# A change to a kernel

A Trainium2 kernel in raw Bass. Each change is traced through the code before it is run; then its result is given, and at the end why.

## The inputs

The reference program's inputs, by name, type and shape:

~~~text
x: float32 [16, 512, 640]
ctx_2048: float32 [16, 512, 1024]
L0_xattn_to_q_w: float32 [640, 640]
L0_xattn_to_k_w: float32 [1024, 640]
L0_xattn_to_v_w: float32 [1024, 640]
L0_xattn_to_k_object_w: float32 [1024, 640]
L0_xattn_to_v_object_w: float32 [1024, 640]
L0_xattn_to_k_others_w: float32 [1024, 640]
L0_xattn_to_v_others_w: float32 [1024, 640]
L0_xattn_to_k_ip_w: float32 [1024, 640]
L0_xattn_to_v_ip_w: float32 [1024, 640]
L0_xattn_to_out_w: float32 [640, 640]
L0_xattn_to_out_b: float32 [640]
~~~

## The kernel

This version passes the check below. Parts that the changes do not touch are left out, as marked.

~~~python
from contextlib import ExitStack
import concourse.bass as bass
from concourse import mybir
ALU = mybir.AluOpType
ACT = mybir.ActivationFunctionType
AX_X = mybir.AxisListType.X
F32 = mybir.dt.float32
F32R = mybir.dt.float32r
BF16 = mybir.dt.bfloat16
BATCH = 16
TOK = 512
CH = 640
CTX = 1024
HD = 32
P = 128
QC = CH // P
CC = CTX // P
HPU = P // HD
N_TXT, N_OBJ, N_OTH = 77, 4, 4
SMALL = N_TXT + N_OBJ + N_OTH
N_IP = TOK - SMALL
REST = P - SMALL
GROUPS = 4
SCALE = float(HD) ** -0.5
HI, LO = 0, 1
PASSES = ((HI, HI), (HI, LO), (LO, HI))
# ... lines 27 to 34 left out
RUN_IP = RUN_REST + N_REST_RUNS
RUNS = RUN_IP + BATCH
RAW = 4
# ... lines 38 to 40 left out
def wait(eng, sem, value):
    if isinstance(value, int) and value <= 0:
        return
    eng.wait_ge(sem, value)
def project_context(nc, d):
    with ExitStack() as ctx:
        def sb(name, shape, dt):
            return ctx.enter_context(nc.sbuf_tensor(name, shape, dt))
        def sem(name):
            return ctx.enter_context(nc.semaphore(name))
# ... lines 51 to 55 left out
        k_ps = ctx.enter_context(nc.psum_tensor("k_ps", [P, 2, 512], F32))
        v_ps = ctx.enter_context(nc.psum_tensor("v_ps", [P, 2, 2, 512], F32))
        raw_in = [sem(f"raw_in{r}") for r in range(RAW)]
# ... lines 59 to 97 left out
        PER_TURN = 2
        TURNS = (BATCH - PER_TURN) // PER_TURN
        D_PIECE, D_K, D_V = PER_TURN * CC, PER_TURN * QC, PER_TURN * len(tiles(RUN_IP))
        def ctx_src(run0, i, n):
            g, rows = group_of(run0), slice(n * P, (n + 1) * P)
# ... lines 103 to 106 left out
            if g == "rest":
                return d["ctxT_rest"][rows, (run0 - RUN_REST) * width(run0):(run0 - RUN_REST + 1) * width(run0)]
            return d[f"ctxT_{g}"][rows, :]
# ... lines 110 to 119 left out
        def _(sp):
            def load(k0, i, src):
                wait(sp, piece_lo, k0 - RAW + 1 + D_PIECE * i)
                sp.dma_start(raw[:, k0 % RAW, 0:src.shape[-1]], src).then_inc(raw_in[k0 % RAW], 16)
            def load_w(name):
                for n in range(CC):
                    load(CC * LOT[("w", name)] + n, 0, d[name][n * P:(n + 1) * P, :])
            load_w("k_txt")
            for n in range(CC):
                load(CC * LOT[("c", 0)] + n, 0, ctx_src(0, 0, n))
            load_w("v_txt")
            def store_k(run0, i, m):
                k0, g, n = k_base[run0] + m, group_of(run0), width(run0)
                wait(sp, k_lo, k0 + 1 + D_K * i)
                for part in (HI, LO):
                    rows = slice(m * P, (m + 1) * P)
                    if g == "ip":
                        dst = d["kT"][run0 - RUN_IP + PER_TURN * i, part, rows, SMALL:TOK]
                        src = k_out[:, k0 % 2, part, 1:n]
                    else:
                        at, size = {"txt": (0, N_TXT), "obj": (N_TXT, N_OBJ), "oth": (N_TXT + N_OBJ, N_OTH)}[g]
                        b0 = TXT_B * run0 if g == "txt" else 0
                        dst = d["kT"][b0:b0 + n // size, part, rows, at:at + size].rearrange("b p t -> p b t")
                        src = k_out[:, k0 % 2, part, 0:n].rearrange("p (b t) -> p b t", t=size)
                    sp.dma_start(dst, src.bitcast(F32)).then_inc(k_stored[k0 % 2], 16)
            def store_v(run0, i, t):
                v0, g, (a, rows) = v_base[run0] + t, group_of(run0), tiles(run0)[t]
                if g == "ip":
                    dst = d["v_ip_rows"][run0 - RUN_IP + PER_TURN * i, t * P:(t + 1) * P, :]
                else:
                    a += {"txt": run0, "rest": run0 - RUN_REST}.get(g, 0) * width(run0)
                    dst = d[f"v_{g}_rows"][a:a + rows, :]
                wait(sp, v_sb, v0 + 1 + D_V * i)
                sp.dma_start(dst, v_out[0:rows, v0 % 2, :]).then_inc(v_stored[v0 % 2], 16)
            def one_run(run0, i):
                blocks = k_blocks(run0)
                for n in range(CC):
                    if run0 < RUNS - 1:
                        load(CC * LOT[("c", run0 + 1)] + n, i, ctx_src(run0 + 1, i, n))
                    if n < blocks:
                        store_k(run0, i, n)
                    elif n - blocks < len(tiles(run0)):
                        store_v(run0, i, n - blocks)
                for name, _, after in W_ORDER:
                    if after == run0:
                        load_w(name)
            in_turns(sp, one_run)
            for r in range(2):
                sp.wait_ge(k_stored[r], 32 * ((k_base[RUNS] - r + 1) // 2))
                sp.wait_ge(v_stored[r], 16 * ((v_base[RUNS] - r + 1) // 2))
        @block.scalar
        def _(act):
            def split_hi(k0, i, dst, n):
                wait(act, raw_in[k0 % RAW], 16 * (k0 // RAW + 1) + 16 * (D_PIECE // RAW) * i)
                nc.scalar.activation(dst, raw[:, k0 % RAW, 0:n], ACT.Copy).then_inc(piece_hi, 1)
            def split_ctx(run0, i, n):
                if n == 0:
                    wait(act, v_acc, v_base[max(run0 - 1, 0)] + D_V * i)
                split_hi(CC * LOT[("c", run0)] + n, i, c[:, run0 % 2, HI, n, 0:width(run0)], width(run0))
            def split_w(name, after):
                wait(act, v_acc, v_base[after + 1])
                for n in range(CC):
                    split_hi(CC * LOT[("w", name)] + n, 0, w[:, SLOT[name], HI, n, :], CH)
# ... lines 183 to 186 left out
            def keep_k(run0, i, m):
# ... lines 188 to 190 left out
                nc.scalar.activation(k_out[:, k0 % 2, HI, 0:n], k_ps[:, k0 % 2, 0:n], ACT.Copy).then_inc(k_hi, 1)
            def keep_v(run0, i, t):
                v0, rows = v_base[run0] + t, tiles(run0)[t][1]
                wait(act, v_acc, v0 + 1 + D_V * i)
                wait(act, v_stored[v0 % 2], 16 * (v0 // 2) + 8 * D_V * i)
                nc.scalar.activation(v_out[0:rows, v0 % 2, :].rearrange("p (a n) -> p a n", a=2),
                                     v_ps[0:rows, v0 % 2, :, 0:CH // 2], ACT.Copy).then_inc(v_sb, 1)
            def one_run(run0, i):
                blocks = k_blocks(run0)
                for n in range(CC):
# ... lines 201 to 204 left out
                    elif n - blocks < len(tiles(run0)):
                        keep_v(run0, i, n - blocks)
                for name, _, after in W_ORDER:
# ... lines 208 to 211 left out
        def _(dve):
            def split_lo(k0, i, hi, lo, n):
                wait(dve, piece_hi, k0 + 1 + D_PIECE * i)
                nc.vector.tensor_tensor(lo, raw[:, k0 % RAW, 0:n], hi.bitcast(F32), ALU.subtract).then_inc(piece_lo, 1)
            def split_ctx(run0, i, n):
                b, wd = run0 % 2, width(run0)
                split_lo(CC * LOT[("c", run0)] + n, i, c[:, b, HI, n, 0:wd], c[:, b, LO, n, 0:wd], wd)
            def split_w(name):
                s = SLOT[name]
                for n in range(CC):
                    split_lo(CC * LOT[("w", name)] + n, 0, w[:, s, HI, n, :], w[:, s, LO, n, :], CH)
# ... lines 223 to 226 left out
            def keep_k(run0, i, m):
                k0, n = k_base[run0] + m, width(run0)
                wait(dve, k_hi, k0 + 1 + D_K * i)
                nc.vector.tensor_tensor(k_out[:, k0 % 2, LO, 0:n], k_ps[:, k0 % 2, 0:n],
                                        k_out[:, k0 % 2, HI, 0:n].bitcast(F32), ALU.subtract).then_inc(k_lo, 1)
            def one_run(run0, i):
# ... lines 233 to 237 left out
                for name, _, after in W_ORDER:
# ... lines 239 to 242 left out
        def _(pe):
            def one_run(run0, i):
                g, n, b = group_of(run0), width(run0), run0 % 2
                wg = "ip" if g == "rest" else g
                wait(pe, piece_lo, ready(run0) + D_PIECE * i)
                for m in range(k_blocks(run0)):
                    k0, s = k_base[run0] + m, SLOT[f"k_{wg}"]
                    wait(pe, k_lo, k0 - 1 + D_K * i)
                    for q in range(CC):
                        for z, (pw, px) in enumerate(PASSES):
                            last = nc.tensor.matmul(k_ps[:, k0 % 2, 0:n], w[:, s, pw, q, m * P:(m + 1) * P],
                                                    c[:, b, px, q, 0:n], start=(q == 0 and z == 0),
                                                    stop=(q == CC - 1 and z == len(PASSES) - 1))
                    last.then_inc(k_acc, 1)
                s = SLOT[f"v_{wg}"]
                for t, (a, rows) in enumerate(tiles(run0)):
                    v0 = v_base[run0] + t
                    wait(pe, v_sb, v0 - 1 + D_V * i)
                    for half in range(2):
                        for q in range(CC):
                            for z, (px, pw) in enumerate(PASSES):
                                last = nc.tensor.matmul(
                                    v_ps[0:rows, v0 % 2, half, 0:CH // 2], c[:, b, px, q, a:a + rows],
                                    w[:, s, pw, q, half * (CH // 2):(half + 1) * (CH // 2)],
                                    start=(q == 0 and z == 0), stop=(q == CC - 1 and z == len(PASSES) - 1))
                    last.then_inc(v_acc, 1)
# ... lines 269 to 288 stand in the diff
            return ctx.enter_context(nc.sbuf_tensor(name, shape, dt))
        def psum(name, shape):
            return ctx.enter_context(nc.psum_tensor(name, shape, F32))
        def sem(name):
# ... lines 293 to 316 stand in the diff
        st_ps = psum("st_ps", [P, 2, 512])
        o_ps = psum("o_ps", [P, 512])
        m_ps = psum("m_ps", [P, 512])
        const_in = sem("const_in")
        raw_in = [sem(f"raw2_in{r}") for r in range(XR)]
        x_hi, x_lo = sem("x_hi"), sem("x_lo")
        rows_set = sem("rows_set")
        q_acc, q_hi, q_lo = sem("q_acc"), sem("q_hi"), sem("q_lo")
        q_packed = [sem(f"q_packed{r}") for r in range(RING)]
        k_packed = [sem(f"k_packed{r}") for r in range(RING)]
        v_in = [sem(f"v_in{r}") for r in range(RING)]
        s_done = sem("s_done")
        s_max = sem("s_max")
        s_exp = sem("s_exp")
        row_max = sem("row_max")
        sm_sub = sem("sm_sub")
        sm_exp = sem("sm_exp")
        sm_sum = sem("sm_sum")
        ln_done = sem("ln_done")
        lse_step = sem("lse_step")
        lse_t = sem("lse_t")
        lse_sb = sem("lse_sb")
        lse_packed = [sem(f"lse_packed{r}") for r in range(RING)]
        st_done = sem("st_done")
        p_done = sem("p_done")
        pv_done = sem("pv_done")
# ... lines 343 to 350 stand in the diff
            return k // RING + 1 + (LOOP // RING) * i
        def batch(k, i):
# ... lines 353 to 359 stand in the diff
            for m in range(PRELUDE):
                slot(m, 0)
# ... lines 362 to 375 stand in the diff
        @block.sync
# ... lines 377 to 402 stand in the diff
                    sp.dma_start(vt[row:row + n, r, 0, :], d[f"v_{g}_rows"][bass.ds(b * n, n), cols]).then_inc(v_in[r], 16)
# ... lines 404 to 438 stand in the diff
            pe.wait_ge(rows_set, RING * HPU)
# ... lines 440 to 446 stand in the diff
                    t = t0 + z
                    last = nc.tensor.matmul(s_ps[:, n % 2, z, :], qpack[0:ROWS_S, u % RING, j, t * P:(t + 1) * P],
                                            kpack[0:ROWS_S, u % RING, j, :], start=True, stop=True)
                last.then_inc(s_done, 1)
            def scores_t(u, items, i):
                r = u % RING
                if items[0] == 0:
                    wait(pe, lse_packed[r], 16 * use(u, i))
                for x in items:
                    kt, j = x // HPU, x % HPU
                    wait(pe, p_done, count(ITEMS, u, i, x - 1))
                    nc.tensor.matmul(st_ps[:, x % 2, :], kpack[0:ROWS_ST, r, j, kt * P:(kt + 1) * P],
                                     qpack[0:ROWS_ST, r, j, :], start=True, stop=True).then_inc(st_done, 1)
            def values(u, kt, i):
                r = u % RING
                if kt == 0:
                    wait(pe, v_in[r], 16 * 5 * use(u, i))
                    wait(pe, o_lo, count(1, u, i))
# ... lines 465 to 475 stand in the diff
                    c, (pw, px) = n // len(PASSES), PASSES[n % len(PASSES)]
                    last = nc.tensor.matmul(m_ps[:, :], wq[:, pw, c, cols], xs[:, px, c, :], start=(n == 0),
                                            stop=(n == QC * len(PASSES) - 1))
                if products[-1] == QC * len(PASSES) - 1:
# ... lines 480 to 501 stand in the diff
                    if there(u, i):
                        scores(u, p, i)
                    u, items = items_at(m, k)
# ... lines 505 to 519 stand in the diff
            in_slots(pe, slot)
        @block.scalar
        def _(act):
            def split_hi(n, i, dst, width):
# ... lines 524 to 551 stand in the diff
                wait(act, lse_step, count(3, u, i))
# ... lines 553 to 681 stand in the diff
           "wq": "to_q_w", "wo": "to_out_w"}
def build(nc, d):
    project_context(nc, d)
    attend(nc, d)
def kernel(**inputs):
    import numpy as _np
    import concourse.bacc as _bacc
    from concourse import mybir as _mybir
    from concourse.bass_utils import run_bass_kernel_spmd as _run
    x, context = _np.asarray(inputs["x"]), _np.asarray(inputs["ctx_2048"])
    host = {"xT": x.transpose(0, 2, 1), "ctxT": context.transpose(0, 2, 1)}
    by_channel = context.transpose(2, 0, 1)
    at = 0
    for g, n in (("txt", N_TXT), ("obj", N_OBJ), ("oth", N_OTH), ("rest", REST)):
        host[f"ctxT_{g}"] = by_channel[:, :, at:at + n].reshape(CTX, BATCH * n)
# ... lines 697 to 702 stand in the diff
    for g in range(GROUPS):
        rows[[g, GROUPS + g], bounds[g]:bounds[g + 1]] = 1
    host["group_rows"] = rows
    host["ident"] = _np.eye(P, dtype=_np.float32)
    nc = _bacc.Bacc("TRN2", target_bir_lowering=False, num_devices=1)
    arrays, d = {}, {}
    for name, a in host.items():
        arrays[f"in_{name}"] = _np.ascontiguousarray(a)
        d[name] = nc.dram_tensor(f"in_{name}", a.shape, F32, kind="ExternalInput").ap()
    d["kT"] = nc.dram_tensor("kT", (BATCH, 2, CH, TOK), F32, kind="Internal").ap()
    for g, n in (("txt", N_TXT), ("obj", N_OBJ), ("oth", N_OTH), ("rest", REST)):
        d[f"v_{g}_rows"] = nc.dram_tensor(f"v_{g}_rows", (BATCH * n, CH), F32, kind="Internal").ap()
    d["v_ip_rows"] = nc.dram_tensor("v_ip_rows", (BATCH, TOK - P, CH), F32, kind="Internal").ap()
    d["yT"] = nc.dram_tensor("out_yT", (BATCH, CH, TOK), F32, kind="ExternalOutput").ap()
    build(nc, d)
    r = _run(nc, [arrays], core_ids=[0])
    return _np.ascontiguousarray(r.results[0]["out_yT"].transpose(0, 2, 1))
~~~

## The check

Each version is built for the chip and then run in the instruction-level simulator with its race detector on. The run must end, and the outputs must be finite and agree with the reference within bounds. A version can fail by a data race, a semaphore race, a deadlock, NaN or inf, wrong values, a read of memory that it has not written, or a refusal by the build. The simulator fills memory that was never written with NaN and refuses most reads of bytes that still belong to an earlier tile.

## Change 1, to the kernel above

~~~diff
--- before.py
+++ after.py
@@ -269,20 +269,25 @@
             in_turns(pe, one_run)
 UNITS = BATCH * QC
 RING = 3
-LOOP = RING * QC
+LOOP = 2 * RING * QC
 STEPS = 8
 QT = TOK // P
 KT = TOK // P
 PAIRS = HPU * QT // 2
 ITEMS = HPU * KT
-PR = 8
-XR = 3
+PR = 6
+XR = 5
+HR = 2 * QC
+W_COLS = CH // 2
 ROWS_S = 3 * HD
 ROWS_ST = ROWS_S + 2 * GROUPS
 BLOCKS = ((HI, HI), (LO, HI), (HI, LO))
 IP = GROUPS - 1
-Y_STEPS = range(2, 2 + QC)
-LAST_LAG = 5
+PARTS = ((0, HPU // 2), (HPU // 2, HPU))
+PAIRS_UPTO = [2 * to for _, to in PARTS]
+Q_PRODUCTS = {6: (0, 4), 7: (4, 10)}
+Y_LAG = 9
+Y_PRODUCTS = {2: (0, 4), 3: (4, 8), 4: (8, 12), 5: (12, 15)}
 def attend(nc, d):
     with ExitStack() as ctx:
         def sb(name, shape, dt):
@@ -293,24 +298,22 @@
             return ctx.enter_context(nc.semaphore(name))
         wq = sb("wq", [P, 2, QC, CH], F32R)
         wo = sb("wo", [P, 2, QC, CH], F32R)
-        xraw = sb("xraw", [P, XR, CH], F32)
+        xraw = sb("xraw", [P, XR, TOK], F32)
         xs = sb("xs", [P, 2, QC, TOK], F32R)
         q_out = sb("q_out", [P, 2, TOK], F32R)
         qpack = sb("qpack", [P, RING, HPU, TOK], F32R)
         kpack = sb("kpack", [P, RING, HPU, TOK], F32R)
-        group_rows = sb("group_rows", [P, TOK], F32)
         vt = sb("vt", [P, RING, KT, P], F32)
         small = sb("small", [P, HPU * QT, SMALL], F32)
-        negmax = sb("negmax", [P, RING, QT, GROUPS, HPU], F32)
-        sums = sb("sums", [P, RING, QT, GROUPS, HPU], F32)
-        logs = sb("logs", [P, QT, GROUPS, HPU], F32)
-        neglse = sb("neglse", [P, QT, GROUPS, HPU], F32)
-        neglse2 = sb("neglse2", [P, QT, 2, GROUPS, HPU], F32R)
+        negmax = sb("negmax", [P, RING, GROUPS, HPU, QT], F32)
+        sums = sb("sums", [P, RING, GROUPS, HPU, QT], F32)
+        logs = sb("logs", [P, GROUPS, HPU, QT], F32)
+        neglse = sb("neglse", [P, GROUPS, HPU, QT], F32)
+        neglse2 = sb("neglse2", [P, 2, GROUPS, HPU, QT], F32R)
         lse_rows = sb("lse_rows", [2 * GROUPS * HPU, TOK], F32R)
-        unused = sb("unused", [P, 2, 2, N_IP], BF16)
         probs = sb("probs", [P, PR, TOK], F32)
-        heads = sb("heads", [P, RING, 2, TOK], F32R)
-        acc = sb("acc", [P, QC, TOK], F32)
+        heads = sb("heads", [P, HR, 2, TOK], F32R)
+        out = sb("out", [P, RING, TOK], F32)
         ident = sb("ident", [P, P], F32)
         bias = sb("bias", [P, QC], F32)
         s_ps = psum("s_ps", [P, 2, 2, 512])
@@ -343,8 +346,8 @@
         o_hi, o_lo = sem("o_hi"), sem("o_lo")
         y_done = sem("y_done")
         y_added = sem("y_added")
-        res_in = [sem(f"res_in{c}") for c in range(QC)]
-        y_out = [sem(f"y_out{c}") for c in range(QC)]
+        res_in = [sem(f"res_in{r}") for r in range(RING)]
+        y_out = [sem(f"y_out{r}") for r in range(RING)]
         def count(per, k, i, more=0):
             return per * k + more + per * LOOP * i
         def use(k, i):
@@ -353,7 +356,7 @@
             return k // QC + (LOOP // QC) * i
         def there(k, i):
             return 0 <= k < UNITS if isinstance(i, int) else True
-        PRELUDE = LAST_LAG
+        PRELUDE = UNITS % LOOP + LOOP
         TURNS = (UNITS - PRELUDE) // LOOP
         assert PRELUDE + TURNS * LOOP == UNITS
         def in_slots(eng, slot):
@@ -362,14 +365,31 @@
             with eng.Fori(0, TURNS) as i:
                 for m in range(PRELUDE, PRELUDE + LOOP):
                     slot(m, i)
-            for m in range(UNITS, UNITS + LAST_LAG):
+            for m in range(UNITS, UNITS + Y_LAG):
                 slot(m, 0)
         def pair_at(m, k):
             return (m - 1, k - 6) if k >= 6 else (m - 2, k + 2)
         def items_at(m, k):
             u, at = (m - 3, k - 3) if k >= 3 else (m - 4, k + 5)
             return u, (2 * at, 2 * at + 1)
-        PIECES_W = 2 * QC
+        def small_groups(h):
+            s = small[:, QT * PARTS[h][0]:QT * PARTS[h][1], :]
+            return s[:, :, 0:N_TXT], s[:, :, N_TXT:SMALL].rearrange("p w (g n) -> p w g n", g=2)
+        def small_stats(tile, u, h):
+            s = tile[:, u % RING, :, PARTS[h][0]:PARTS[h][1], :].rearrange("p g j t -> p (j t) g")
+            return s[:, :, 0], s[:, :, 1:IP]
+        def over_keys(stats, n):
+            dims = len(stats.shape)
+            return stats.unsqueeze(dims).to_broadcast([*stats.shape, n])
+        small_rows = small[ROWS_S:ROWS_ST, :, :].rearrange("p w n -> p (w n)")[:, 0:TOK]
+        def weight_pieces():
+            n = 0
+            for z in range(2):
+                for c in range(QC):
+                    for at in range(0, CH, W_COLS):
+                        yield n, z, c, slice(at, at + W_COLS)
+                        n += 1
+        PIECES_W = 2 * QC * (CH // W_COLS)
         def piece(k, i, c):
             return PIECES_W + k + c
         block = ctx.enter_context(nc.Block())
@@ -377,26 +397,25 @@
         def _(sp):
             sp.dma_start(ident[:, :], d["ident"]).then_inc(const_in, 16)
             sp.dma_start(bias[:, :], d["bias"]).then_inc(const_in, 16)
-            sp.dma_start(group_rows[ROWS_S:ROWS_ST, :], d["group_rows"]).then_inc(const_in, 16)
+            sp.dma_start(small_rows, d["group_rows"]).then_inc(const_in, 16)
             def load(n, i, src):
                 wait(sp, x_lo, n - XR + 1 + LOOP * i)
                 sp.dma_start(xraw[:, n % XR, 0:src.shape[-1]], src).then_inc(raw_in[n % XR], 16)
-            for c in range(QC):
-                sp.dma_start(acc[:, c, :], d["xT"][0, c * P:(c + 1) * P, :]).then_inc(res_in[c], 16)
-            for z, name in enumerate(("wq", "wo")):
-                for c in range(QC):
-                    load(z * QC + c, 0, d[name][c * P:(c + 1) * P, :])
-            def pack(u, i):
+            for n, z, c, cols in weight_pieces():
+                load(n, 0, d[("wq", "wo")[z]][c * P:(c + 1) * P, cols])
+            def pack_keys(u, i):
                 r, b, cols = u % RING, batch(u, i), slice(u % QC * P, (u % QC + 1) * P)
                 wait(sp, st_done, count(ITEMS, u - RING + 1, i))
                 for n, (_, part) in enumerate(BLOCKS):
                     sp.dma_start(kpack[n * HD:(n + 1) * HD, r, :, :].bitcast(F32),
                                  d["kT"][b, part, cols, :].rearrange("(j c) t -> c j t", c=HD)).then_inc(k_packed[r], 16)
+            def pack_queries(u, i):
+                r = u % RING
                 wait(sp, q_lo, count(1, u, i, 1))
                 for n, (part, _) in enumerate(BLOCKS):
-                    for j in range(HPU):
-                        sp.dma_start(qpack[n * HD:(n + 1) * HD, r, j, :].bitcast(F32),
-                                     q_out[j * HD:(j + 1) * HD, part, :].bitcast(F32)).then_inc(q_packed[r], 16)
+                    sp.dma_start(qpack[n * HD:(n + 1) * HD, r, :, :].bitcast(F32), q_out[:, part, :].bitcast(F32)).then_inc(q_packed[r], 16)
+            def load_values(u, i):
+                r, b, cols = u % RING, batch(u, i), slice(u % QC * P, (u % QC + 1) * P)
                 wait(sp, pv_done, count(KT, u - RING + 1, i))
                 row = 0
                 for g, n in (("txt", N_TXT), ("obj", N_OBJ), ("oth", N_OTH), ("rest", REST)):
@@ -404,35 +423,63 @@
                     row += n
                 sp.dma_start(vt[:, r, 1:KT, :], d["v_ip_rows"][b, :, cols].rearrange("(t p) n -> p t n", p=P))\
                     .then_inc(v_in[r], 16)
+            def rows_of(w, i):
+                return batch(w, i), slice(w % QC * P, (w % QC + 1) * P)
             def slot(m, i):
                 if m % QC == 0 and there(m, i):
                     for c in range(QC):
                         load(piece(m, i, c), i, d["xT"][batch(m, i), c * P:(c + 1) * P, :])
+                w = m - Y_LAG - 1
+                if there(w, i):
+                    b, rows = rows_of(w, i)
+                    wait(sp, y_added, count(1, w, i, 1))
+                    sp.dma_start(d["yT"][b, rows, :], out[:, w % RING, :]).then_inc(y_out[w % RING], 16)
+                w = m - Y_LAG
+                if there(w, i):
+                    b, rows = rows_of(w, i)
+                    wait(sp, y_out[w % RING], 16 * (use(w, i) - 1))
+                    sp.dma_start(out[:, w % RING, :], d["xT"][b, rows, :]).then_inc(res_in[w % RING], 16)
+                if there(m - 2, i):
+                    load_values(m - 2, i)
                 u = m - 3
                 if there(u, i):
                     wait(sp, lse_sb, count(1, u, i, 1))
                     sp.dma_start(qpack[ROWS_S:ROWS_ST, u % RING, :, :].bitcast(F32), lse_rows[:, :].bitcast(F32)).then_inc(lse_packed[u % RING], 16)
                 if there(m - 1, i):
-                    pack(m - 1, i)
-                u = m - 5
-                if there(u, i) and u % QC == QC - 1:
-                    b = batch(u, i)
-                    for c in range(QC):
-                        wait(sp, y_added, count(QC, u, i, c + 1))
-                        sp.dma_start(d["yT"][b, c * P:(c + 1) * P, :], acc[:, c, :]).then_inc(y_out[c], 16)
-                    if m < UNITS + LAST_LAG - 1:
-                        for c in range(QC):
-                            wait(sp, y_out[c], 16 * (b + 1))
-                            sp.dma_start(acc[:, c, :], d["xT"][b + 1, c * P:(c + 1) * P, :]).then_inc(res_in[c], 16)
+                    pack_keys(m - 1, i)
+                    pack_queries(m - 1, i)
             in_slots(sp, slot)
-            for c in range(QC):
-                sp.wait_ge(y_out[c], 16 * BATCH)
+            w = UNITS - 1
+            b, rows = rows_of(w, 0)
+            sp.wait_ge(y_added, UNITS)
+            sp.dma_start(d["yT"][b, rows, :], out[:, w % RING, :]).then_inc(y_out[w % RING], 16)
+            for r in range(RING):
+                sp.wait_ge(y_out[r], 16 * len(range(r, UNITS, RING)))
         @block.gpsimd
         def _(pool):
             pool.wait_ge(const_in, 48)
             for r in range(RING):
                 for j in range(HPU):
-                    nc.gpsimd.tensor_copy(kpack[ROWS_S:ROWS_ST, r, j, :], group_rows[ROWS_S:ROWS_ST, :]).then_inc(rows_set, 1)
+                    nc.gpsimd.tensor_copy(kpack[ROWS_S:ROWS_ST, r, j, :], small_rows).then_inc(rows_set, 1)
+            def split_lo(n, i, hi, lo):
+                wait(pool, x_hi, n + 1 + LOOP * i)
+                nc.gpsimd.tensor_tensor(lo, xraw[:, n % XR, 0:TOK], hi.bitcast(F32), ALU.subtract).then_inc(x_lo, 1)
+            def less_max(u, i):
+                txt, two = small_groups(0)
+                m_txt, m_two = small_stats(negmax, u, 0)
+                wait(pool, row_max, count(4, u, i, 2))
+                nc.gpsimd.tensor_tensor(txt, txt, over_keys(m_txt, N_TXT), ALU.add).then_inc(sm_sub, 1)
+                nc.gpsimd.tensor_tensor(two, two, over_keys(m_two, N_OBJ), ALU.add).then_inc(sm_sub, 1)
+            def slot(m, i):
+                if m == 0:
+                    pool.wait_ge(x_lo, PIECES_W)
+                    pool.wait_ge(rows_set, RING * HPU)
+                for k in range(STEPS):
+                    if m % QC == 0 and k < QC and there(m, i):
+                        split_lo(piece(m, i, k), i, xs[:, HI, k, :], xs[:, LO, k, :])
+                    if k == 2 and there(m - 2, i):
+                        less_max(m - 2, i)
+            in_slots(pool, slot)
         @block.tensor
         def _(pe):
             pe.wait_ge(const_in, 48)
@@ -440,7 +487,7 @@
             def scores(u, p, i):
                 j, t0, n = p // 2, 2 * (p % 2), PAIRS * u + p
                 if p == 0:
-                    wait(pe, q_packed[u % RING], 16 * len(BLOCKS) * HPU * use(u, i))
+                    wait(pe, q_packed[u % RING], 16 * len(BLOCKS) * use(u, i))
                     wait(pe, k_packed[u % RING], 16 * len(BLOCKS) * use(u, i))
                 wait(pe, s_exp, count(PAIRS, u, i, p - 1))
                 for z in range(2):
@@ -465,11 +512,14 @@
                 wait(pe, p_done, count(ITEMS, u, i, HPU * (kt + 1)))
                 for j in range(HPU):
                     last = nc.tensor.matmul(o_ps[j * HD:(j + 1) * HD, :], vt[:, r, kt, j * HD:(j + 1) * HD],
-                                            probs[:, (HPU * kt + j) % PR, :], start=(kt == 0), stop=(kt == KT - 1))
+                                            probs[:, (ITEMS * u + HPU * kt + j) % PR, :], start=(kt == 0), stop=(kt == KT - 1))
                 last.then_inc(pv_done, 1)
             def queries(u, i, products):
                 if products[0] == 0:
-                    wait(pe, y_added, count(QC, u - 4, i))
+                    if there(u - Y_LAG, i):
+                        wait(pe, y_added, count(1, u - Y_LAG, i, 1))
+                    else:
+                        wait(pe, lse_sb, count(1, u - 2, i))
                     wait(pe, x_lo, piece(u // QC * QC, i, QC) + LOOP * i)
                 cols = slice(u % QC * P, (u % QC + 1) * P)
                 for n in products:
@@ -480,22 +530,28 @@
                     last.then_inc(q_acc, 1)
             def transpose_lse(u, i):
                 wait(pe, q_lo, count(1, u, i, 3) if there(u + 2, i) else UNITS)
+                if not there(u + 2, i):
+                    wait(pe, y_added, count(1, u + 3 - Y_LAG, i))
                 wait(pe, lse_step, count(3, u, i, 3))
                 for t in range(QT):
                     last = nc.tensor.transpose(m_ps[0:2 * GROUPS * HPU, t * P:(t + 1) * P],
-                                               neglse2[:, t, :, :, :].bitcast(F32).rearrange("p a g j -> p (a g j)"),
+                                               neglse2[:, :, :, :, t].bitcast(F32).rearrange("p a g j -> p (a g j)"),
                                                ident[:, :])
                 last.then_inc(lse_t, 1)
-            def output(u, i, c):
-                if c == 0:
-                    wait(pe, o_lo, count(1, u, i, 1))
-                    wait(pe, lse_sb, count(1, u, i, 3) if there(u + 2, i) else UNITS)
-                if c > 0 or not there(u + 2, i):
-                    wait(pe, y_added, count(QC, u, i, c))
-                for n, (pw, po) in enumerate(PASSES):
-                    last = nc.tensor.matmul(m_ps[:, :], wo[:, pw, u % QC, c * P:(c + 1) * P], heads[:, u % RING, po, :],
-                                            start=(n == 0), stop=(n == len(PASSES) - 1))
-                last.then_inc(y_done, 1)
+            def output(w, i, products):
+                if products[0] == 0:
+                    wait(pe, o_lo, count(1, w // QC * QC, i, QC))
+                    if there(w + Y_LAG - 3, i):
+                        wait(pe, lse_sb, count(1, w + Y_LAG - 3, i, 1))
+                    else:
+                        wait(pe, y_added, count(1, w, i))
+                cols = slice(w % QC * P, (w % QC + 1) * P)
+                for n in products:
+                    z, (pw, po) = n // len(PASSES), PASSES[n % len(PASSES)]
+                    last = nc.tensor.matmul(m_ps[:, :], wo[:, pw, z, cols], heads[:, (w // QC * QC + z) % HR, po, :],
+                                            start=(n == 0), stop=(n == QC * len(PASSES) - 1))
+                if products[-1] == QC * len(PASSES) - 1:
+                    last.then_inc(y_done, 1)
             def slot(m, i):
                 for k in range(STEPS):
                     u, p = pair_at(m, k)
@@ -505,15 +561,13 @@
                     if there(u, i):
                         scores_t(u, items, i)
                     if k == 0 and there(m - 1, i):
-                        queries(m - 1, i, range(10, QC * len(PASSES)))
+                        queries(m - 1, i, range(Q_PRODUCTS[STEPS - 1][1], QC * len(PASSES)))
                     if k == 1 and there(m - 3, i):
                         transpose_lse(m - 3, i)
-                    if k in Y_STEPS and there(m - 5, i):
-                        output(m - 5, i, k - Y_STEPS[0])
-                    if k == 6 and there(m, i):
-                        queries(m, i, range(0, 4))
-                    if k == 7 and there(m, i):
-                        queries(m, i, range(4, 10))
+                    if k in Y_PRODUCTS and there(m - Y_LAG, i):
+                        output(m - Y_LAG, i, range(*Y_PRODUCTS[k]))
+                    if k in Q_PRODUCTS and there(m, i):
+                        queries(m, i, range(*Q_PRODUCTS[k]))
                     for at, lag, kt in ((5, 3, 0), (7, 3, 1), (1, 4, 2), (3, 4, 3)):
                         if k == at and there(m - lag, i):
                             values(m - lag, kt, i)
@@ -524,28 +578,27 @@
                 wait(act, raw_in[n % XR], 16 * (n // XR + 1) + 16 * (LOOP // XR) * i)
                 nc.scalar.activation(dst, xraw[:, n % XR, 0:width], ACT.Copy).then_inc(x_hi, 1)
             nc.scalar.preload_act_table_set("natural_log_exp_and_others")
-            for z, w in enumerate((wq, wo)):
-                for c in range(QC):
-                    split_hi(z * QC + c, 0, w[:, HI, c, :], CH)
+            for n, z, c, cols in weight_pieces():
+                split_hi(n, 0, (wq, wo)[z][:, HI, c, cols], W_COLS)
             def prob(u, items, i):
                 for x in items:
                     wait(act, st_done, count(ITEMS, u, i, x + 1))
-                    if x % HPU == 0:
-                        wait(act, pv_done, count(KT, u, i, x // HPU - 1))
-                    nc.scalar.activation(probs[:, x % PR, :], st_ps[:, x % 2, :], ACT.Exp).then_inc(p_done, 1)
+                    if x % 2 == 0:
+                        wait(act, pv_done, count(KT, u, i, (x + 1 - PR) // HPU + 1))
+                    nc.scalar.activation(probs[:, (ITEMS * u + x) % PR, :], st_ps[:, x % 2, :], ACT.Exp).then_inc(p_done, 1)
             def ip_sums(u, p, i):
                 j, t0, n, r = p // 2, 2 * (p % 2), PAIRS * u + p, u % RING
                 wait(act, s_max, count(2 * PAIRS, u, i, 2 * (p + 1)))
                 for z in range(2):
                     t = t0 + z
-                    last = nc.scalar.activation(unused[:, n % 2, z, :], s_ps[:, n % 2, z, SMALL:TOK], ACT.Exp,
-                                                bias=negmax[:, r, t, IP, j:j + 1],
-                                                accum_out=sums[:, r, t, IP, j:j + 1])
+                    last = nc.scalar.activation(s_ps[:, n % 2, z, SMALL:TOK], s_ps[:, n % 2, z, SMALL:TOK], ACT.Exp,
+                                                bias=negmax[:, r, IP, j, t:t + 1],
+                                                accum_out=sums[:, r, IP, j, t:t + 1])
                 last.then_inc(s_exp, 1)
             def small_exp(u, h, i):
                 wait(act, sm_sub, count(4, u, i, 2 * (h + 1)))
-                half = small[:, h * 8:(h + 1) * 8, :]
-                nc.scalar.activation(half, half, ACT.Exp).then_inc(sm_exp, 1)
+                part = small[:, QT * PARTS[h][0]:QT * PARTS[h][1], :]
+                nc.scalar.activation(part, part, ACT.Exp).then_inc(sm_exp, 1)
             def logs_of(u, i):
                 wait(act, sm_sum, count(4, u, i, 4))
                 wait(act, s_exp, count(PAIRS, u, i, PAIRS))
@@ -553,129 +606,136 @@
                 nc.scalar.activation(logs[:, :, :, :], sums[:, u % RING, :, :, :], ACT.Ln).then_inc(ln_done, 1)
             def slot(m, i):
                 for k in range(STEPS):
-                    if k == 0 and there(m - 3, i):
-                        logs_of(m - 3, i)
                     u, items = items_at(m, k)
                     if there(u, i):
                         prob(u, items, i)
-                    if k == 0 and there(m - 1, i):
-                        u = m - 1
-                        wait(act, q_acc, count(1, u, i, 1))
-                        if not isinstance(i, int) or u > 0:
-                            wait(act, q_packed[(u - 1) % RING], 16 * len(BLOCKS) * HPU * use(u - 1, i))
-                        nc.scalar.activation(q_out[:, HI, :], m_ps[:, :], ACT.Copy, scale=SCALE).then_inc(q_hi, 1)
+                    if k == 0 and there(m - 3, i):
+                        logs_of(m - 3, i)
+                    if k == 6 and there(m - 2, i):
+                        small_exp(m - 2, 1, i)
                     u, p = pair_at(m, k)
                     if there(u, i):
                         ip_sums(u, p, i)
-                    if k in (3, 7) and there(m - 2, i):
-                        small_exp(m - 2, k // 4, i)
-                    if k == 4 and there(m - 4, i):
-                        u = m - 4
-                        wait(act, pv_done, count(KT, u, i, KT))
-                        wait(act, y_done, count(QC, u - 1, i, 1))
-                        nc.scalar.activation(heads[:, u % RING, HI, :], o_ps[:, :], ACT.Copy).then_inc(o_hi, 1)
-                    if m % QC == 0 and k < QC and there(m, i):
-                        if k == 0:
-                            wait(act, q_acc, count(1, m, i))
-                        split_hi(piece(m, i, k), i, xs[:, HI, k, :], TOK)
+                    if k == 3 and there(m - 2, i):
+                        small_exp(m - 2, 0, i)
             in_slots(act, slot)
         @block.vector
         def _(dve):
             def split_lo(n, i, hi, lo, width):
                 wait(dve, x_hi, n + 1 + LOOP * i)
                 nc.vector.tensor_tensor(lo, xraw[:, n % XR, 0:width], hi.bitcast(F32), ALU.subtract).then_inc(x_lo, 1)
-            for z, w in enumerate((wq, wo)):
-                for c in range(QC):
-                    split_lo(z * QC + c, 0, w[:, HI, c, :], w[:, LO, c, :], CH)
+            for n, z, c, cols in weight_pieces():
+                split_lo(n, 0, (wq, wo)[z][:, HI, c, cols], (wq, wo)[z][:, LO, c, cols], W_COLS)
             def pair_max(u, p, i):
                 j, t0, n, r = p // 2, 2 * (p % 2), PAIRS * u + p, u % RING
                 wait(dve, s_done, count(PAIRS, u, i, p + 1))
-                nc.vector.tensor_reduce(negmax[:, r, t0:t0 + 2, IP, j], s_ps[:, n % 2, :, SMALL:TOK], AX_X, ALU.max,
+                nc.vector.tensor_reduce(negmax[:, r, IP, j, t0:t0 + 2], s_ps[:, n % 2, :, SMALL:TOK], AX_X, ALU.max,
                                         negate=True).then_inc(s_max, 1)
-                if p % (PAIRS // 2) == 0:
-                    wait(dve, sm_sum, count(4, u - 1, i, 2 + 2 * (p // (PAIRS // 2))))
+                if u == 0 and p == 0:
+                    wait(dve, rows_set, RING * HPU)
+                for h, (first, _) in enumerate(PARTS):
+                    if p == 2 * first:
+                        wait(dve, sm_sum, count(4, u - 1, i, 2 + 2 * h))
                 w = j * QT + t0
                 nc.vector.tensor_copy(small[:, w:w + 2, :], s_ps[:, n % 2, :, 0:SMALL]).then_inc(s_max, 1)
-            def halves(h):
-                s = small[:, h * 8:(h + 1) * 8, :]
-                return (s[:, :, 0:N_TXT].rearrange("p (j t) n -> p j t n", t=QT),
-                        s[:, :, N_TXT:SMALL].rearrange("p (j t) (g n) -> p j t g n", t=QT, g=2))
-            def stat(tile, r, h):
-                s = tile[:, r, :, :, 2 * h:2 * h + 2]
-                return (s[:, :, 0, :].rearrange("p t j -> p j t"), s[:, :, 1:3, :].rearrange("p t g j -> p j t g"))
-            def less_max(u, h, i):
-                (txt, two), (m_txt, m_two) = halves(h), stat(negmax, u % RING, h)
-                wait(dve, s_max, count(2 * PAIRS, u, i, PAIRS * (h + 1)))
+            def small_max(u, h, i):
+                txt, two = small_groups(h)
+                m_txt, m_two = small_stats(negmax, u, h)
+                wait(dve, s_max, count(2 * PAIRS, u, i, 2 * PAIRS_UPTO[h]))
                 nc.vector.tensor_reduce(m_txt, txt, AX_X, ALU.max, negate=True).then_inc(row_max, 1)
-                for j in range(2):
-                    last = nc.vector.tensor_reduce(m_two[:, j], two[:, j], AX_X, ALU.max, negate=True)
-                last.then_inc(row_max, 1)
-                wait(dve, row_max, count(4, u, i, 2 * (h + 1)))
-                nc.vector.tensor_tensor(txt, txt, m_txt.unsqueeze(3).to_broadcast([P, 2, QT, N_TXT]), ALU.add)\
-                    .then_inc(sm_sub, 1)
-                for j in range(2):
-                    last = nc.vector.tensor_tensor(two[:, j], two[:, j],
-                                                   m_two[:, j].unsqueeze(3).to_broadcast([P, QT, 2, N_OBJ]), ALU.add)
-                last.then_inc(sm_sub, 1)
+                nc.vector.tensor_reduce(m_two, two, AX_X, ALU.max, negate=True).then_inc(row_max, 1)
+            def less_max(u, i):
+                txt, two = small_groups(1)
+                m_txt, m_two = small_stats(negmax, u, 1)
+                wait(dve, row_max, count(4, u, i, 4))
+                nc.vector.tensor_tensor(txt, txt, over_keys(m_txt, N_TXT), ALU.add).then_inc(sm_sub, 1)
+                nc.vector.tensor_tensor(two, two, over_keys(m_two, N_OBJ), ALU.add).then_inc(sm_sub, 1)
             def small_sums(u, h, i):
-                (txt, two), (s_txt, s_two) = halves(h), stat(sums, u % RING, h)
+                txt, two = small_groups(h)
+                s_txt, s_two = small_stats(sums, u, h)
                 wait(dve, sm_exp, count(2, u, i, h + 1))
                 nc.vector.tensor_reduce(s_txt, txt, AX_X, ALU.add).then_inc(sm_sum, 1)
-                for j in range(2):
-                    last = nc.vector.tensor_reduce(s_two[:, j], two[:, j], AX_X, ALU.add)
-                last.then_inc(sm_sum, 1)
-            def lse_parts(u, i):
-                wait(dve, lse_t, count(1, u, i))
-                wait(dve, ln_done, count(1, u, i, 1))
-                nc.vector.tensor_tensor(neglse[:, :, :, :], negmax[:, u % RING, :, :, :], logs[:, :, :, :],
-                                        ALU.subtract).then_inc(lse_step, 1)
-                wait(dve, lse_step, count(3, u, i, 1))
-                nc.vector.tensor_copy(neglse2[:, :, HI, :, :], neglse[:, :, :, :]).then_inc(lse_step, 1)
-                wait(dve, lse_step, count(3, u, i, 2))
-                nc.vector.tensor_tensor(neglse2[:, :, LO, :, :], neglse[:, :, :, :],
-                                        neglse2[:, :, HI, :, :].bitcast(F32), ALU.subtract).then_inc(lse_step, 1)
+                nc.vector.tensor_reduce(s_two, two, AX_X, ALU.add).then_inc(sm_sum, 1)
+            def lse_part(u, i, part):
+                if part == 0:
+                    wait(dve, lse_t, count(1, u, i))
+                    wait(dve, ln_done, count(1, u, i, 1))
+                    nc.vector.tensor_tensor(neglse[:, :, :, :], negmax[:, u % RING, :, :, :], logs[:, :, :, :],
+                                            ALU.subtract).then_inc(lse_step, 1)
+                else:
+                    wait(dve, lse_step, count(3, u, i, part))
+                if part == 1:
+                    nc.vector.tensor_copy(neglse2[:, HI, :, :, :], neglse[:, :, :, :]).then_inc(lse_step, 1)
+                elif part == 2:
+                    nc.vector.tensor_tensor(neglse2[:, LO, :, :, :], neglse[:, :, :, :],
+                                            neglse2[:, HI, :, :, :].bitcast(F32), ALU.subtract).then_inc(lse_step, 1)
+            def queries_hi(u, i):
+                wait(dve, q_acc, count(1, u, i, 1))
+                if not isinstance(i, int) or u > 0:
+                    wait(dve, q_packed[(u - 1) % RING], 16 * len(BLOCKS) * use(u - 1, i))
+                nc.vector.tensor_scalar(q_out[:, HI, :], m_ps[:, :], SCALE, None, ALU.mult).then_inc(q_hi, 1)
+            def queries_lo(u, i):
+                wait(dve, q_hi, count(1, u, i, 1))
+                nc.vector.scalar_tensor_tensor(out=q_out[:, LO, :], in0=m_ps[:, :], scalar=SCALE,
+                                               in1=q_out[:, HI, :].bitcast(F32), op0=ALU.mult,
+                                               op1=ALU.subtract).then_inc(q_lo, 1)
+            def heads_hi(u, i):
+                wait(dve, pv_done, count(KT, u, i, KT))
+                wait(dve, y_done, count(1, u // QC * QC, i, -QC))
+                nc.vector.tensor_copy(heads[:, u % HR, HI, :], o_ps[:, :]).then_inc(o_hi, 1)
+            def heads_lo(u, i):
+                wait(dve, o_hi, count(1, u, i, 1))
+                nc.vector.tensor_tensor(heads[:, u % HR, LO, :], o_ps[:, :], heads[:, u % HR, HI, :].bitcast(F32),
+                                        ALU.subtract).then_inc(o_lo, 1)
+            def split_hi(n, i, dst):
+                wait(dve, raw_in[n % XR], 16 * (n // XR + 1) + 16 * (LOOP // XR) * i)
+                nc.vector.tensor_copy(dst, xraw[:, n % XR, :]).then_inc(x_hi, 1)
             def lse_keep(u, i):
                 wait(dve, lse_t, count(1, u, i, 1))
                 if not isinstance(i, int) or u > 0:
                     wait(dve, lse_packed[(u - 1) % RING], 16 * use(u - 1, i))
                 nc.vector.tensor_copy(lse_rows[:, :], m_ps[0:2 * GROUPS * HPU, :]).then_inc(lse_sb, 1)
-            def add_output(u, i, c):
-                wait(dve, y_done, count(QC, u, i, c + 1))
-                if u % QC == 0:
-                    wait(dve, res_in[c], 16 * (batch(u, i) + 1))
-                    dve.wait_ge(const_in, 48)
-                    nc.vector.scalar_tensor_tensor(out=acc[:, c, :], in0=m_ps[:, :], scalar=bias[:, c:c + 1],
-                                                   in1=acc[:, c, :], op0=ALU.add, op1=ALU.add).then_inc(y_added, 1)
-                else:
-                    wait(dve, y_added, count(QC, u - 1, i, c + 1))
-                    nc.vector.tensor_tensor(acc[:, c, :], m_ps[:, :], acc[:, c, :], ALU.add).then_inc(y_added, 1)
+            def add_output(w, i):
+                wait(dve, y_done, count(1, w, i, 1))
+                wait(dve, res_in[w % RING], 16 * use(w, i))
+                nc.vector.scalar_tensor_tensor(out=out[:, w % RING, :], in0=m_ps[:, :],
+                                               scalar=bias[:, w % QC:w % QC + 1], in1=out[:, w % RING, :],
+                                               op0=ALU.add, op1=ALU.add).then_inc(y_added, 1)
             def slot(m, i):
                 for k in range(STEPS):
                     u, p = pair_at(m, k)
                     if there(u, i):
                         pair_max(u, p, i)
-                    if k == 0 and there(m - 3, i):
-                        lse_parts(m - 3, i)
-                    if k == 0 and there(m - 1, i):
-                        wait(dve, q_hi, count(1, m - 1, i, 1))
-                        nc.vector.scalar_tensor_tensor(out=q_out[:, LO, :], in0=m_ps[:, :], scalar=SCALE,
-                                                       in1=q_out[:, HI, :].bitcast(F32), op0=ALU.mult,
-                                                       op1=ALU.subtract).then_inc(q_lo, 1)
+                    if k == 0:
+                        if there(m - 3, i):
+                            lse_part(m - 3, i, 0)
+                        if there(m - 1, i):
+                            queries_hi(m - 1, i)
+                        if there(m - 3, i):
+                            lse_part(m - 3, i, 1)
+                        if there(m - 1, i):
+                            queries_lo(m - 1, i)
+                        if there(m - 3, i):
+                            lse_part(m - 3, i, 2)
                     if k == 1 and there(m - 3, i):
                         lse_keep(m - 3, i)
-                    if k in Y_STEPS and there(m - 5, i):
-                        add_output(m - 5, i, k - Y_STEPS[0])
-                    if k in (2, 6) and there(m - 2, i):
-                        less_max(m - 2, k // 4, i)
+                    if k in (1, 5) and there(m - 2, i):
+                        small_max(m - 2, k // 4, i)
+                    if k == max(Y_PRODUCTS) and there(m - Y_LAG, i):
+                        add_output(m - Y_LAG, i)
+                    if k == 5 and there(m - 2, i):
+                        less_max(m - 2, i)
+                    if k == 4 and there(m - 4, i):
+                        heads_hi(m - 4, i)
                     if k in (4, 7) and there(m - 2, i):
                         small_sums(m - 2, k // 6, i)
                     if k == 4 and there(m - 4, i):
-                        u = m - 4
-                        wait(dve, o_hi, count(1, u, i, 1))
-                        nc.vector.tensor_tensor(heads[:, u % RING, LO, :], o_ps[:, :],
-                                                heads[:, u % RING, HI, :].bitcast(F32), ALU.subtract).then_inc(o_lo, 1)
+                        heads_lo(m - 4, i)
                     if m % QC == 0 and k < QC and there(m, i):
-                        split_lo(piece(m, i, k), i, xs[:, HI, k, :], xs[:, LO, k, :], TOK)
+                        if k == 0:
+                            wait(dve, q_acc, count(1, m, i))
+                        split_hi(piece(m, i, k), i, xs[:, HI, k, :])
+            dve.wait_ge(const_in, 48)
             in_slots(dve, slot)
 WEIGHTS = {"k_txt": "to_k_w", "v_txt": "to_v_w", "k_obj": "to_k_object_w", "v_obj": "to_v_object_w",
            "k_oth": "to_k_others_w", "v_oth": "to_v_others_w", "k_ip": "to_k_ip_w", "v_ip": "to_v_ip_w",
@@ -697,6 +757,7 @@
         at += n
     for name, source in WEIGHTS.items():
         host[name] = _np.asarray(inputs[f"L0_xattn_{source}"])
+    host["wq"] = host["wq"].reshape(CH, QC, HPU, HD).transpose(0, 1, 3, 2).reshape(CH, CH)
     host["bias"] = _np.asarray(inputs["L0_xattn_to_out_b"]).reshape(QC, P).T
     bounds = [0, N_TXT, N_TXT + N_OBJ, SMALL, TOK]
     rows = _np.zeros((2 * GROUPS, TOK), _np.float32)
~~~

### Trace

1. Diff inventory.
- Constants: LOOP 15→30, PR 8→6, XR 3→5, HR=10, half-width weight pieces, PARTS, Q_PRODUCTS, Y_LAG=9, Y_PRODUCTS.
- Buffers: `xraw`, `heads`, `out` (replacing `acc`), statistics re-laid as group, head, tile; `group_rows` and `unused` removed.
- Semaphores: `res_in` and `y_out` are per ring slot, PRELUDE is 50, and `small_rows` is a view of `small`.
- SP: half-width weight loads, `pack` split in three, per-unit residual load and store.
- Pool: x low parts, first-half `less_max`.
- PE: `output` contracts a whole batch per unit in `m_ps`; `probs` index is global.
- ACT: loses the query, head and x copies; `ip_sums` writes `s_ps` in place.
- DVE: gains those copies and reorders its steps.
- Host: `wq` columns permuted.

2. Loop arithmetic. UNITS = 80, so PRELUDE = 80 % 30 + 30 = 50 and TURNS = 1; slots 50..79 form the loop and 80..88 the tail. 30 divides by RING 3, XR 5 and HR 10, and 16·30 = 480 divides by PR 6, so every static slot index repeats correctly.

3. Space, in bytes per partition: wq and wo 51200, xraw 10240, xs 20480, q_out 4096, qpack and kpack 49152, vt 6144, small 5440, negmax and sums 1536, logs and neglse 512, neglse2 512, lse_rows 2048, probs 12288, heads 40960, out 6144, ident and bias 532. The total is 211284. The Trainium skill's SBUF page leaves about 208 KiB after the descriptor scratch, so about 1,500 bytes remain. It fits, narrowly. PSUM is 4+2+1+1 = 8 banks.

4. Raw ring. There are 20 weight pieces; x pieces are n = 20+m+c. `load` waits `x_lo` ≥ n−4, so n−5 is released. `x_hi` has two producers: DVE's weight splits wait `x_hi` up to 20 before DVE adds its own. `x_lo` likewise: `pool.wait_ge(x_lo, PIECES_W)` orders Pool after DVE. `raw_in` for n=20 expects 16·5, which is the fifth use of slot 0. For xs, DVE waits `q_acc` ≥ m before overwriting the old batch, and `q_acc` implies that Pool's lows were done.

5. Is `small` free when it serves as the row source? The DMA raises `const_in`, Pool waits 48 and copies, and DVE's first copy into `small` waits `rows_set` ≥ 12. `small` rows hold 16·85 = 1360 elements, so the 512-element view is inside. PE also waits `rows_set`.

6. Query layout. `wq` columns within a chunk become c·4+j, so `q_out` partition c·4+j flattens onto qpack[c, j], and keys are loaded as "(j c) t -> c j t". The shape pair [128,512] to [32,4,512] is the same flattening as `lse_rows` [32,512] onto [8,4,512], with equal element counts. Three DMAs give 48 per use, the value that `scores` and `queries_hi` wait for.

7. `m_ps`, one bank shared by queries, transpose and output. Query 0 starts unguarded. For query 1, `lse_sb` ≥ −1 is no wait; does anything protect DVE's reading of query 0? In slot 1, step 6, `scores(0, 0)` comes first on PE and waits `q_packed[0]`, whose DMA followed `q_lo` ≥ 1. Query 2 is covered by `q_packed[1]`. Query 3 waits `lse_sb` ≥ 1. From u=9, `y_added` ≥ u−8 covers output(u−9) in the same slot. The transpose waits `q_lo` ≥ u+3; `output` waits `lse_sb` ≥ m−2.

8. The tail of `m_ps`. Slot 81: the transpose of 78 waits `q_lo` 80 and `y_added` ≥ 72, covering output 71 of slot 80. Slot 83: output 74 has no unit 80, so it waits `y_added` ≥ 74. Nothing is uncovered.

9. `heads`. Unit u reuses slot u−10. `y_done` ≥ 5b−5 covers all outputs through batch b−2; its last output is in slot 5b+3 and the copy in slot 5b+4, so no cycle. `output` waits `o_lo` ≥ 5b+5; head 5b+4 is finished in slot 5b+8, step 4, and output 5b starts in slot 5b+9, step 2. Contraction index z pairs wo row block z with head unit 5b+z, and columns follow w % 5, matching `bias` and `yT` rows.

10. `probs` with six slots. Items x, x+1 replace x−6, x−5, and the wait is pv_done ≥ 4u+(x−5)//4+1. x=0: 4u−1, covering item 16u−5 (kt 2). x=2: 4u. x=6: 4u+1. x=14: 4u+3. Can this stall? values kt 0 is in step 5 after items 4,5 are scored and needs items 0..3; items 6,7 are scored in step 6. kt 1 follows items 8,9, kt 2 follows 12,13. For the next unit, kt 3 in step 3 comes after its items 0,1, before items 2,3 in step 4. Every needed `values` precedes.

11. `sm_sub` now has two producers. Could DVE's half-1 increments satisfy ACT's 4u+2? Before `less_max` in step 5, DVE runs `small_sums(u, 0)` in step 4, which waits `sm_exp` ≥ 2u+1; ACT raised that after `sm_sub` ≥ 4u+2, reachable only through Pool. In reverse, Pool's next pair waits `row_max` 4(u+1)+2, after DVE's step-7 `small_sums(u, 1)` confirmed 4u+4. Each value has one source.

12. Statistics. `PAIRS_UPTO` is [4, 8]; `s_max` ≥ 16u+8 holds after pair 3 in step 1, and 16u+16 after pair 7 in step 5. "(j t)" merges strides 4 and 1; two is [P,8,2,4] and its statistic [P,8,2], so ranks stay at three free dimensions. `small` reuse at p=0 and p=4 waits `sm_sum` 4(u−1)+2 and +4. Pool touches SBUF only and its two instructions use disjoint columns.

13. In-place `ip_sums`. ACT waits s_max ≥ 16u+2(p+1), so both DVE reads of the pair are complete; the fp32 write to PSUM is legal by the PSUM page, and `scores` waits `s_exp` before rewriting those banks. `logs` is protected by `lse_step` 3u, `neglse` by `lse_t` ≥ u.

14. `out`. The load of w waits `y_out` 16·(w//3) for the earlier store; the add waits `res_in` 16·use, and the store waits `y_added` ≥ w+1. The final sums are 27, 27 and 26 stores, with unit 79 stored after the slots.

15. Cross-engine order in slot m. SP's `pack_keys(m−1)` needs `scores_t` of m−4 through step 2, before `scores(m−1)` in step 6; SP's lse copy needs DVE step 1, before `scores_t(m−3)` in step 3. DVE's step-4 sums need ACT step 3, Pool step 2 and DVE step 1. DVE's step-5 add needs PE step 5, which needs ACT step 4. ACT's step-6 exp needs DVE step 5. No wait reaches forward.

16. Forecast. No fault was found; the remaining risk is the narrow SBUF margin and unprinted builder rules. The riskiest new access is query 1's overwrite of `m_ps`, closed by `wait(pe, q_packed[u % RING], 16 * len(BLOCKS) * use(u, i))` in `scores`. The version is expected to pass.

Verdict before the run: it passes the check (chance of passing: 84 in 100).

### Result

The version passed the check.

## Why change 1 passed

A near version failed with a data race:

~~~text
RaceCondition: Serialization hazard (Pool instruction with Q7 core 0 reading SBUF partitions 96-111 then Pool instruction with Q7 core 6 reading SBUF partitions 96-111): the earlier instruction is Pool instruction #16 and engine Pool is only synchronized with Pool instructions through #4 when the current instruction issues; two Q7 cores both reading, or both writing, the same 16 SBUF partitions at the same time can corrupt data and hang the Pool engine (seen on trn2 hardware). Make the Pool engine wait for the earlier instruction's completion before it issues the current one.
Earlier instruction:
[cut]
~~~

From that version to this one:

~~~diff
--- before.py
+++ after.py
@@ -270,5 +270,5 @@
 UNITS = BATCH * QC
 RING = 3
-LOOP = RING * QC
+LOOP = 2 * RING * QC
 STEPS = 8
 QT = TOK // P
@@ -474,4 +474,5 @@
                 if m == 0:
                     pool.wait_ge(x_lo, PIECES_W)
+                    pool.wait_ge(rows_set, RING * HPU)
                 for k in range(STEPS):
                     if m % QC == 0 and k < QC and there(m, i):
@@ -512,5 +513,5 @@
                 for j in range(HPU):
                     last = nc.tensor.matmul(o_ps[j * HD:(j + 1) * HD, :], vt[:, r, kt, j * HD:(j + 1) * HD],
-                                            probs[:, (HPU * kt + j) % PR, :], start=(kt == 0), stop=(kt == KT - 1))
+                                            probs[:, (ITEMS * u + HPU * kt + j) % PR, :], start=(kt == 0), stop=(kt == KT - 1))
                 last.then_inc(pv_done, 1)
             def queries(u, i, products):
@@ -583,7 +584,7 @@
                 for x in items:
                     wait(act, st_done, count(ITEMS, u, i, x + 1))
-                    if x % HPU == 0:
-                        wait(act, pv_done, count(KT, u, i, x // HPU - 1))
-                    nc.scalar.activation(probs[:, x % PR, :], st_ps[:, x % 2, :], ACT.Exp).then_inc(p_done, 1)
+                    if x % 2 == 0:
+                        wait(act, pv_done, count(KT, u, i, (x + 1 - PR) // HPU + 1))
+                    nc.scalar.activation(probs[:, (ITEMS * u + x) % PR, :], st_ps[:, x % 2, :], ACT.Exp).then_inc(p_done, 1)
             def ip_sums(u, p, i):
                 j, t0, n, r = p // 2, 2 * (p % 2), PAIRS * u + p, u % RING
~~~

The riskiest change moves work onto Pool. The twelve row copies read `small_rows`, which starts at partition 96 (`ROWS_S = 3 * HD`) and has eight rows. Counted from the operand's start partition, core 0 serves 96-111. The next Pool compute instruction is `split_lo` at slot 0, whose operands start at partition 0, so core 6 serves 96-111.

`pool.wait_ge(rows_set, RING * HPU)` under `if m == 0` keeps them apart: each copy adds 1, so 12 means that all have finished. `pool.wait_ge(x_lo, PIECES_W)` cannot do this, because those 20 increments are DVE's. Every later Pool operand starts at partition 0, so each core keeps its own partitions.

The near version lacks the `rows_set` wait. Its message names core 0, then core 6, reading 96-111; likely one of the last copies, then the first `split_lo`. The Trainium skill's GPSIMD page says that consecutive Pool instructions are no barrier between the cores. That two reads of the same 16 partitions are already a hazard comes from the message.

On a chip. No chip run of this version is shown, and a pass in the simulator leaves that open.

The trace in hindsight. The forecast was right, but its reasons leave out the place where the near version failed. Step 5 follows `rows_set` to DVE and PE and omits Pool's own wait for 12. Of Pool's instructions, step 12 looks only at the two of `less_max`, and step 16 names `m_ps` as the riskiest access. No step compares the copies' start at partition 96 with `split_lo`'s start at 0. Step 11 decided the two-producer count on `sm_sub`, and steps 7 and 8 the order on `m_ps`; these hold when recounted. The pass settles step 16's open doubts: the margin of about 1,500 bytes in step 3 and the builder's acceptance.

To carry over. A wait on another engine's count does not cover it unless that engine had waited for those instructions, directly or through another engine.
